# A change to a kernel

A Trainium2 kernel in raw Bass. Each change is traced through the code before it is run; then its result is given, and at the end why.

## The inputs

From the reference program:

~~~python
kernel_name = 'mk_xattn_seq_d1_seqx_r4_c5e457'
~~~

The reference program's inputs, by name, type and shape:

~~~text
x: float32 [4, 512, 512]
ctx_2048: float32 [4, 64, 512]
mask_Bx1xSxS2_ff0: float32 [4, 1, 512, 64]
L0_xattn_Wq: float32 [512, 512]
L0_xattn_bq: float32 [512]
L0_xattn_Wk: float32 [512, 128]
L0_xattn_bk: float32 [128]
L0_xattn_Wv: float32 [512, 128]
L0_xattn_bv: float32 [128]
L0_xattn_Wo: float32 [512, 512]
L0_xattn_bo: float32 [512]
L0_xattn_gamma: float32 [512]
L0_xattn_beta: float32 [512]
~~~

## The kernel

This version passes the check below. Parts that the changes do not touch are left out, as marked.

~~~python
from contextlib import ExitStack
import numpy as np
import concourse.bass as bass
from concourse import mybir
ALU = mybir.AluOpType
ACT = mybir.ActivationFunctionType
AX = mybir.AxisListType
F32 = mybir.dt.float32
F32R = mybir.dt.float32r
BF16 = mybir.dt.bfloat16
P = 128
B, L, S, D = 4, 512, 64, 512
NH, KVH = 32, 8
HD = D // NH
NC = D // P
HPC = NH // NC
KPC = KVH // NC
PAIRS = HPC // 2
GRP = NH // KVH
BLK = 32
NB = L // BLK
EPS = 1e-6
SCALE = 0.25
C_ID, C_HEAD = 0, P
C_HALF = C_HEAD + GRP
C_PART = C_HALF + 2
C_EARLY = C_PART + 1
C_MASK, C_SPREAD = C_EARLY, C_EARLY + P
C_MAX = C_SPREAD + NC * P
C_SUM = C_MAX + PAIRS * P
C_ALL = C_SUM + (NC + 2) * BLK
ITEMS = {
    "lead": ["Q0", "Q1", "Q2"],
    "first": ["Q3", "Q0", "Q1", "Q2", "R0", "R1", "R2", "R3"],
    "loop": ["Q3", "O0", "O1", "Q0", "Q1", "O2", "Q2", "O3", "R0", "R1", "R2", "R3"],
    "last": ["Q3", "O0", "O1", "O2", "O3", "R0", "R1", "R2", "R3"],
}
BEFORE = len(ITEMS["lead"]) + len(ITEMS["first"])
PER_LOOP = len(ITEMS["loop"])
def item(b, name, part):
    at = ITEMS[part].index(name)
    if part == "lead":
        return at
    if part == "first":
        return len(ITEMS["lead"]) + at
    return PER_LOOP * b - PER_LOOP + BEFORE + at
def bank_of(name, part):
    return item(1, name, part) % 2
def cross_attention(nc, x_t, x_n, ctx_t, mask_t, wq, bq, wk, bk, wv, bv, wo, bo, gamma, beta, consts, out):
    with ExitStack() as ctx:
        def sb(name, shape, dt=F32):
            return ctx.enter_context(nc.sbuf_tensor(name, shape, dt))
        def sem(name):
            return ctx.enter_context(nc.semaphore(name))
# ... lines 55 to 63 left out
        gamma_sb = sb("gamma_sb", [P, D])
        beta_sb = sb("beta_sb", [P, D])
# ... lines 66 to 69 left out
        xt_raw = sb("xt_raw", [P, NC, L])
# ... lines 71 to 91 left out
        o_sb = sb("o_sb", [P, NC, L])
# ... lines 93 to 95 left out
        o_hi = sb("o_hi", [P, NC, L], F32R)
        o_lo = sb("o_lo", [P, NC, L], F32R)
# ... lines 98 to 100 left out
        mean_var = sb("mean_var", [P, NC, 2])
        var_eps = sb("var_eps", [P, NC])
        rstd = sb("rstd", [P, NC])
        eps = sb("eps", [P, 1])
        neg_half = sb("neg_half", [P, 1])
        ps_s = ctx.enter_context(nc.psum_tensor("ps_s", [P, PAIRS, L], F32))
        ps_o = ctx.enter_context(nc.psum_tensor("ps_o", [P, L], F32))
        ps_z = ctx.enter_context(nc.psum_tensor("ps_z", [P, L], F32))
        ps_w = ctx.enter_context(nc.psum_tensor("ps_w", [P, 2, L], F32))
# ... lines 110 to 116 left out
        y_dma = [sem(f"y_dma{t}") for t in range(NC)]
# ... lines 118 to 121 left out
        zeroed = sem("zeroed")
# ... lines 123 to 157 left out
        item_done = sem("item_done")
        last_out_done = sem("last_out_done")
        q_read = sem("q_read")
        q_hi_done = sem("q_hi_done")
        norm_done = sem("norm_done")
        o_hi_ready = sem("o_hi_ready")
        o_lo_ready = sem("o_lo_ready")
        end_lo_ready = sem("end_lo_ready")
        res_ready = sem("res_ready")
        resid_done = sem("resid_done")
        stats_done = sem("stats_done")
        mean_done = sem("mean_done")
        gamma_done = sem("gamma_done")
        eps_done = sem("eps_done")
        rstd_done = sem("rstd_done")
        scaled = sem("scaled")
        y_ready = sem("y_ready")
# ... lines 175 to 237 left out
        def _(pe):
# ... lines 239 to 256 left out
            def spread_item(bt, c, bank, free=None, second=0):
                pe.wait_ge(rsum_ready, bt + 1 + second)
                if free:
                    pe.wait_ge(*free)
                sel = const_r[:, C_SPREAD - C_EARLY + c * P:C_SPREAD - C_EARLY + (c + 1) * P]
                mm(ps_w[:, bank, :], sel, rsum_parts[:, second, :], start=True, stop=True).then_inc(item_done, 1)
# ... lines 263 to 268 left out
            def out_item(bt, t, bank, free=None):
                if free:
                    pe.wait_ge(*free)
                pe.wait_ge(o_lo_ready, 4 * bt + 4)
                for c in range(NC):
                    last = out_products(ps_w[:, bank, :], c, t)
                last.then_inc(item_done, 1)
# ... lines 276 to 292 left out
            def shift(b, c):
                if isinstance(b, int) and b == 0 and c == 0:
                    pe.wait_ge(neg_pick_ready, 1)
                pe.wait_ge(max_ready, 4 * b + c + 1)
                for j in range(PAIRS):
                    last = mm(ps_s[:, j, :], neg_pick[:, j * P:(j + 1) * P], max_rows[:],
                              start=False, stop=True, skip_group_check=True)
                    if j % 2 == 1:
                        last.then_inc(shifted, 1)
            def outputs(b, c):
                i = 4 * b + c
                pe.wait_ge(exp_done, 2 * i + 2)
                if not (isinstance(i, int) and i == 0):
                    pe.wait_ge(o_copied, i)
                if c == 0:
                    pe.wait_ge(v_ready, b + 1)
                for j in range(PAIRS):
                    mm(ps_o[BLK * j:BLK * (j + 1), :], v_blk[:, KPC * c + j // 2, :, :], probs[:, c % 2, j, :],
                       start=True, stop=True)
# ... lines 312 to 321 left out
                              probs[:, c % 2, j, :], start=c == 0 or split and c == 3,
                              stop=c == NC - 1 or split and c == 2, skip_group_check=True)
                last.then_inc(pv_done, 1)
            def shift_with_values(b, c, before, split=False):
                last_step = (b, c - 1) if c else (b - 1, NC - 1)
                if before:
                    outputs(*last_step)
                shift(b, c)
                if not before:
                    outputs(*last_step)
                sums(*last_step, split)
            pe.wait_ge(k_in, 2 * 16)
            for k in range(NC):
                last = mm(ps_o[:, 0:B * S], wk_sb[:, k, :], ctx_sb[:, k, :], start=k == 0, stop=k == NC - 1)
            last.then_inc(kt_done, 1)
            def v_item(b):
                if b == 0:
                    pe.wait_ge(v_in, 2 * 16)
                if b == 2:
                    pe.wait_ge(v_copied, 1)
                for k in range(NC):
                    for h in range(2):
                        last = mm(ps_z[h * S:(h + 1) * S, b * P:(b + 1) * P], ctx_sb[:, k, b * S:(b + 1) * S],
                                  wv_sb[:, k, :], start=k == 0, stop=k == NC - 1)
                last.then_inc(v_done, 1)
# ... lines 347 to 365 left out
            def pair_of_steps(b, part):
                tail = part == "loop"
                if part == "lead":
                    v_item(0)
                    v_item(1)
                scores(b + 1, 0)
                q_item(b + 1, 1, bank_of("Q1", part), (resid_done, 4 * b - 2) if tail else None)
                if tail:
                    out_item(b - 1, 2, bank_of("O2", part))
                elif part == "lead":
                    v_item(2)
                if part == "lead":
                    shift(b + 1, 0)
                    v_item(3)
                else:
                    shift_with_values(b + 1, 0, before=not tail)
                scores(b + 1, 1)
                q_item(b + 1, 2, bank_of("Q2", part))
                if tail:
                    out_item(b - 1, 3, bank_of("O3", part), (resid_done, 4 * b - 1))
                if not tail:
                    outputs(b + 1, 0)
                shift(b + 1, 1)
                if tail:
                    outputs(b + 1, 0)
                if part != "lead":
                    spread_item(b, 0, bank_of("R0", part), (q_read, 4 * b + 7) if tail else None)
                sums(b + 1, 0)
                if part != "lead":
                    spread_item(b, 1, bank_of("R1", part), (resid_done, 4 * b) if tail else (q_read, 4 * b + 7))
                    spread_item(b, 2, bank_of("R2", part), (norm_done, 4 * b + 1))
                    spread_item(b, 3, bank_of("R3", part), (norm_done, 4 * b + 2))
            def iteration(b, part):
                tail = part != "first"
                scores(b, 2)
                q_item(b, 3, bank_of("Q3", part), (norm_done, 4 * b - 1) if tail else None)
                if tail:
                    out_item(b - 1, 0, bank_of("O0", part))
                shift_with_values(b, 2, before=not tail)
                scores(b, 3)
                if tail:
                    out_item(b - 1, 1, bank_of("O1", part))
                if part != "last":
                    q_item(b + 1, 0, bank_of("Q0", part), (resid_done, 4 * b - 3) if tail else None)
                else:
                    out_item(b - 1, 2, bank_of("O2", part), (resid_done, 4 * b - 3))
                shift_with_values(b, 3, before=not tail, split=part == "last")
                if part == "last":
                    out_item(b - 1, 3, bank_of("O3", part), (resid_done, 4 * b - 2))
                else:
                    pair_of_steps(b, part)
            pair_of_steps(-1, "lead")
            iteration(0, "first")
# ... lines 419 to 423 left out
            def start_tile(t):
                pe.wait_ge(res_ready, 4 * b + t + 1)
                mm(ps_s[:, t, :], const[:, C_ID:C_ID + P], xt_raw[:, t, :], start=True, stop=False, skip_group_check=True)
            pe.wait_ge(exp_done, 8 * B)
            start_tile(0)
            outputs(b, 3)
            sums(b, 3, split=True)
            spread_item(b, 0, bank_of("R0", "last"), (resid_done, 4 * b - 1))
            spread_item(b, 1, bank_of("R1", "last"), (resid_done, 4 * b))
            start_tile(1)
            spread_item(b, 2, bank_of("R2", "last"), (norm_done, 4 * b + 1))
            start_tile(2)
            start_tile(3)
            for c in range(NC):
                if c in (0, 3):
                    pe.wait_ge(end_lo_ready, 1 + c // 3)
                else:
                    pe.wait_ge(o_lo_ready, 4 * b + c)
                for t in range(NC):
                    last = out_products(ps_s[:, t, :], c, t, first=False)
                    if c == 3:
                        last.then_inc(last_out_done, 1)
                    if c == 2 and t == 0:
                        spread_item(b, 3, bank_of("R3", "last"), (norm_done, 4 * b + 2), second=1)
        @block.scalar
        def _(act):
            act.dma_start(wk_sb[:], wk.rearrange("(k p) n -> p k n", p=P)).then_inc(k_in, 16)
            for k in range(NC):
                act.dma_start(y[:, k, :], wq[k * P:(k + 1) * P, :]).then_inc(y_dma[k], 16)
            go = nc.scalar.activation
            def x_high(b, k):
# ... lines 455 to 460 left out
            def q_high(b, c, n, bank):
                act.wait_ge(item_done, n + 1)
                for h in range(2):
                    r = slice(h * 64, h * 64 + 64)
                    go(q_parts[r, c % 2, h, :], ps_w[r, bank, :], ACT.Identity,
                       bias=bq_sb[r, c:c + 1]).then_inc(q_hi_done, 1)
            def exps(b, c):
                for g in range(2):
                    act.wait_ge(shifted, 2 * (4 * b + c) + g + 1)
                    go(probs[:, c % 2, 2 * g:2 * g + 2, :], ps_s[:, 2 * g:2 * g + 2, :], ACT.Exp).then_inc(exp_done, 1)
            def copy_out(b, c, again):
                act.wait_ge(pv_done, 4 * b + c + 1)
                if again:
                    act.wait_ge(o_lo_ready, 4 * b - 4 + c + 1)
                go(o_sb[:, c, :], ps_o[:], ACT.Copy).then_inc(o_copied, 1)
            def rsum_high(b):
                act.wait_ge(z_read, b + 1)
                go(rsum_hi[:, 0, :], rsum[:, 0, :], ACT.Copy).then_inc(rsum_hi_done, 1)
            def o_high(bt, c):
                act.wait_ge(norm_done, 4 * bt + c + 1)
                go(o_hi[:, c, :], o_sb[:, c, :], ACT.Copy).then_inc(o_hi_ready, 1)
            def scale(bt, t):
                act.wait_ge(gamma_done, 4 * bt + t + 1)
                act.wait_ge(rstd_done, 4 * bt + t + 1)
                go(y[:, t, :], y[:, t, :], ACT.Copy, scale=rstd[:, t:t + 1]).then_inc(scaled, 1)
            act.wait_ge(zeroed, 4)
            go(var_eps[:, 0:1], eps[:], ACT.Exp)
            act.wait_ge(early_in, 16)
            go(pick.rearrange("p (h o d) -> p h o d", h=KVH, d=HD),
               const[:, C_ID:C_ID + P].rearrange("p (h o d) -> p h o d", h=KVH, o=1).broadcast_to([P, KVH, P // HD, HD]),
# ... lines 491 to 506 left out
            def pair_of_steps(b, part):
                tail = part == "loop"
                q_high(b + 1, 1, item(b, "Q1", part), bank_of("Q1", part))
                exps(b + 1, 0)
                if part != "lead":
                    copy_out(b, 3, again=tail)
                if tail:
                    scale(b - 1, 1)
                if part != "lead":
                    rsum_high(b)
                q_high(b + 1, 2, item(b, "Q2", part), bank_of("Q2", part))
                exps(b + 1, 1)
                if part != "lead":
                    o_high(b, 0)
                    o_high(b, 1)
                copy_out(b + 1, 0, again=part != "lead")
                if tail:
                    scale(b - 1, 2)
                if part != "lead":
                    o_high(b, 2)
                    o_high(b, 3)
                if tail:
                    scale(b - 1, 3)
            def iteration(b, part):
                tail = part != "first"
                q_high(b, 3, item(b, "Q3", part), bank_of("Q3", part))
                exps(b, 2)
                copy_out(b, 1, again=tail)
                if part != "last":
                    for k in range(NC):
                        x_high(b + 1, k)
                    act.wait_ge(scores_done, 8 * b + 8)
                    mask_round(b + 1)
                    q_high(b + 1, 0, item(b, "Q0", part), bank_of("Q0", part))
                exps(b, 3)
                copy_out(b, 2, again=tail)
                if tail:
                    scale(b - 1, 0)
                if part == "first":
                    for k in range(NC):
                        act.wait_ge(res_in[k], 16)
                        go(wo_hi[:, k, :], res_x[:, k, :], ACT.Copy).then_inc(wo_hi_ready, 1)
                if part != "last":
                    pair_of_steps(b, part)
            pair_of_steps(-1, "lead")
            iteration(0, "first")
            with act.Fori(1, B - 1) as b:
                iteration(b, "loop")
            iteration(B - 1, "last")
            copy_out(B - 1, 3, again=True)
            for c in range(3):
                o_high(B - 1, c)
            scale(B - 2, 1)
            o_high(B - 1, 3)
            scale(B - 2, 2)
            scale(B - 2, 3)
            for t in range(NC):
                scale(B - 1, t)
        @block.vector
        def _(dve):
            v = nc.vector
            def q_low(b, c, bank):
                for h in range(2):
                    r, o = slice(h * 64, h * 64 + 64), slice(64 - h * 64, 128 - h * 64)
                    dve.wait_ge(q_hi_done, 2 * (4 * b + c) + h + 1)
                    last = v.scalar_tensor_tensor(q_parts[o, c % 2, h, :], ps_w[r, bank, :], bq_sb[r, c:c + 1],
                                                  q_parts[r, c % 2, h, :].bitcast(F32), ALU.add, ALU.subtract)
                last.then_inc(q_read, 1)
# ... lines 575 to 603 left out
            def reciprocals(b, tile=None, chunks=NC, second=0):
                dve.wait_ge(pv_done, 4 * b + chunks)
                if tile:
                    dve.wait_ge(stats_done, 4 * tile[0] + tile[1] + 1)
                v.reciprocal(rsum[:, second, :], ps_z[:]).then_inc(z_read, 1)
                if tile:
                    mean_of(tile[1])
            def round_reciprocals(b, second):
                dve.wait_ge(z_read, b + 1 + second)
                v.tensor_copy(rsum_hi[:, second, :], rsum[:, second, :]).then_inc(rsum_hi_done, 1)
            def split_reciprocals(b, second=0):
                dve.wait_ge(rsum_hi_done, b + 1 + second)
                v.scalar_tensor_tensor(rsum_parts[:, second, :], rsum_hi[:, second, :].bitcast(F32),
                                       const[:, C_PART:C_PART + 1], rsum[:, second, :],
                                       ALU.mult, ALU.add).then_inc(rsum_ready, 1)
            def end_low(b, c):
                dve.wait_ge(o_hi_ready, 4 * b + c + 1)
                v.tensor_tensor(o_lo[:, c, :], o_sb[:, c, :], o_hi[:, c, :].bitcast(F32), ALU.subtract).then_inc(end_lo_ready, 1)
            def normalise(b, c, part, tile=None):
                dve.wait_ge(item_done, item(b, f"R{c}", part) + 1)
                dve.wait_ge(o_copied, 4 * b + c + 1)
                if tile:
                    dve.wait_ge(stats_done, 4 * tile[0] + tile[1] + 1)
                v.tensor_tensor(o_sb[:, c, :], ps_w[:, bank_of(f"R{c}", part), :], o_sb[:, c, :],
                                ALU.mult).then_inc(norm_done, 1)
                if tile:
                    mean_of(tile[1])
            def residual(bt, t, part, tile=None):
                dve.wait_ge(item_done, item(bt + 1, f"O{t}", part) + 1)
                dve.wait_ge(res_ready, 4 * bt + t + 1)
                dve.wait_ge(y_dma[t], 16 * (bt + 1))
                if tile:
                    dve.wait_ge(stats_done, 4 * tile[0] + tile[1] + 1)
                v.tensor_tensor(y[:, t, :], ps_w[:, bank_of(f"O{t}", part), :], res_x[:, t, :], ALU.add).then_inc(resid_done, 1)
                if tile:
                    mean_of(tile[1])
            def statistics(bt, t):
                dve.wait_ge(resid_done, 4 * bt + t + 1)
                v.bn_stats(stats[:, t, :], y[:, t, :]).then_inc(stats_done, 1)
            def mean_of(t):
                v.bn_aggr(mean_var[:, t, :], stats[:, t, :]).then_inc(mean_done, 1)
            def times_gamma(bt, t, src=y):
                dve.wait_ge(mean_done, 4 * bt + t + 1)
                if src is not y:
                    dve.wait_ge(y_dma[t], 16 * (bt + 1))
                v.scalar_tensor_tensor(y[:, t, :], src[:, t, :], mean_var[:, t, 0:1], gamma_sb[:],
                                       ALU.subtract, ALU.mult).then_inc(gamma_done, 1)
            def wq_split(k):
                dve.wait_ge(y_dma[k], 16)
                v.tensor_copy(wq_hi[:, k, :], y[:, k, :]).then_inc(wq_hi_ready, 1)
                dve.wait_ge(wq_hi_ready, k + 1)
# ... lines 655 to 660 left out
            def v_copy(half):
                dve.wait_ge(v_done, 2 * half + 2)
                b = slice(2 * half, 2 * half + 2)
                v.tensor_tensor(v_rows[:, b, :], ps_z[:].rearrange("p (b n) -> p b n", b=B)[:, b, :],
                                bv_sb[:].rearrange("p (o n) -> p o n", o=1).broadcast_to([P, 2, P]), ALU.add).then_inc(v_copied, 1)
# ... lines 666 to 681 left out
            def pair_of_steps(b, part):
                tail = part == "loop"
                if part == "lead":
                    dve.wait_ge(v_in, 2 * 16)
                    v_copy(0)
                maxima(b + 1, 0, (b - 1, 1) if tail else None)
                q_low(b + 1, 1, bank_of("Q1", part))
                if part == "lead":
                    v_copy(1)
                if tail:
                    times_gamma(b - 1, 1)
                    residual(b - 1, 2, part)
                    statistics(b - 1, 2)
                if part != "lead":
                    reciprocals(b, (b - 1, 2) if tail else None)
                maxima(b + 1, 1)
                if part != "lead":
                    split_reciprocals(b)
                q_low(b + 1, 2, bank_of("Q2", part))
                if part != "lead":
                    normalise(b, 0, part)
                if tail:
                    residual(b - 1, 3, part)
                if part != "lead":
                    normalise(b, 1, part)
                if tail:
                    statistics(b - 1, 3)
                    times_gamma(b - 1, 2)
                if part != "lead":
                    normalise(b, 2, part, (b - 1, 3) if tail else None)
                    normalise(b, 3, part)
                if tail:
                    times_gamma(b - 1, 3)
            def iteration(b, part):
                tail = part != "first"
                maxima(b, 2)
                q_low(b, 3, bank_of("Q3", part))
                if tail:
                    residual(b - 1, 0, part)
                    statistics(b - 1, 0)
                maxima(b, 3, (b - 1, 0) if tail else None)
                if part != "last":
                    mask_low(b + 1)
                if tail:
                    residual(b - 1, 1, part)
                    times_gamma(b - 1, 0)
                if part != "last":
                    q_low(b + 1, 0, bank_of("Q0", part))
                if tail:
                    statistics(b - 1, 1)
                if part != "last":
                    pair_of_steps(b, part)
            pair_of_steps(-1, "lead")
            iteration(0, "first")
            with dve.Fori(1, B - 1) as b:
                iteration(b, "loop")
            iteration(B - 1, "last")
            b = B - 1
            reciprocals(b, (b - 1, 1), chunks=3)
            round_reciprocals(b, 0)
            split_reciprocals(b, 0)
            residual(b - 1, 2, "last")
            residual(b - 1, 3, "last")
            normalise(b, 0, "last")
            normalise(b, 1, "last")
            end_low(b, 0)
            reciprocals(b, second=1)
            round_reciprocals(b, 1)
            normalise(b, 2, "last")
            split_reciprocals(b, 1)
            statistics(b - 1, 2)
            times_gamma(b - 1, 1)
            normalise(b, 3, "last", (b - 1, 2))
            statistics(b - 1, 3)
            dve.wait_ge(stats_done, 4 * b)
            end_low(b, 3)
            mean_of(3)
            times_gamma(b - 1, 2)
            times_gamma(b - 1, 3)
            for t in range(NC):
                dve.wait_ge(last_out_done, t + 1)
                if t:
                    dve.wait_ge(stats_done, 4 * b + t)
                v.bn_stats(stats[:, t, :], ps_s[:, t, :]).then_inc(stats_done, 1)
                if t:
                    mean_of(t - 1)
                    times_gamma(b, t - 1, src=ps_s)
            dve.wait_ge(stats_done, 4 * b + 4)
            mean_of(3)
            times_gamma(b, 3, src=ps_s)
            for t in (1, 2, 3):
                dve.wait_ge(scaled, 4 * b + t + 1)
                v.tensor_tensor(y[:, t, :], y[:, t, :], beta_sb[:], ALU.add).then_inc(end_y_ready, 1)
        @block.gpsimd
        def _(pool):
# ... lines 777 to 787 left out
            def v_blocks(b):
                src = v_rows[:, b, :] if isinstance(b, int) else v_rows[:, bass.ds(b, 1), :].rearrange("p o n -> p (o n)")
                half = const[:, C_HALF:C_HALF + 2].rearrange("p (o h r) -> p o h r", o=1, r=1).broadcast_to([P, KVH, 2, HD])
                gp.tensor_tensor(v_blk[:], src.rearrange("p (k o d) -> p k o d", k=KVH, o=1).broadcast_to([P, KVH, 2, HD]),
                                 half, ALU.mult).then_inc(v_ready, 1)
            def x_low(b, k):
                pool.wait_ge(x_hi_ready, 4 * b + k + 1)
                gp.tensor_tensor(x_lo[:, k, :], xt_raw[:, k, :], x_hi[:, k, :].bitcast(F32), ALU.subtract).then_inc(x_lo_ready, 1)
            def o_low(bt, c):
                pool.wait_ge(o_hi_ready, 4 * bt + c + 1)
                gp.tensor_tensor(o_lo[:, c, :], o_sb[:, c, :], o_hi[:, c, :].bitcast(F32), ALU.subtract).then_inc(o_lo_ready, 1)
            def add_bo(bt, t, place=res_x):
                if place is res_x:
                    pool.wait_ge(res_in[t], 16 * (bt + 2))
                else:
                    pool.wait_ge(last_x_in[t], 16)
                gp.tensor_tensor(place[:, t, :], place[:, t, :], bo_sb[:], ALU.add).then_inc(res_ready, 1)
            def inv_std(bt, t):
                m = 4 * bt + t + 1
                pool.wait_ge(mean_done, m)
                gp.tensor_tensor(var_eps[:, t:t + 1], mean_var[:, t, 1:2], eps[:], ALU.add).then_inc(eps_done, 1)
                pool.wait_ge(eps_done, m)
                gp.tensor_tensor(rstd[:, t:t + 1], var_eps[:, t:t + 1], neg_half[:], ALU.pow).then_inc(rstd_done, 1)
            def add_beta(bt, t):
                pool.wait_ge(scaled, 4 * bt + t + 1)
                gp.tensor_tensor(y[:, t, :], y[:, t, :], beta_sb[:], ALU.add).then_inc(y_ready, 1)
            gp.memset(max_cols[:], 0.0).then_inc(zeroed, 1)
            gp.memset(oth_max[:], 0.0).then_inc(zeroed, 1)
            gp.memset(eps[:], EPS).then_inc(zeroed, 1)
            gp.memset(neg_half[:], -0.5).then_inc(zeroed, 1)
            for k in range(NC):
                x_low(0, k)
            pool.wait_ge(early_in, 16)
            for c in range(NC):
                if c % 2 == 0:
                    pool.wait_ge(rep_copied_a, 1 + c // 2)
                    pool.wait_ge(rep_copied_d, 1 + c // 2)
                if c == 2:
                    pool.wait_ge(v_copied, 1)
                    v_blocks(0)
                k_blocks(0, c)
            pool.wait_ge(v_copied, 2)
            pool.wait_ge(zeroed, 4)
            pool.wait_ge(vec_in, 3 * 16)
            def blocks(b, c):
                pool.wait_ge(scores_done, 8 * b + 2 * c + 2)
                k_blocks(b + 1, c)
            def pair_of_steps(b, part):
                tail = part == "loop"
                blocks(b, 2)
                if tail:
                    inv_std(b - 1, 1)
                    add_beta(b - 1, 1)
                pool.wait_ge(pv_done, 4 * b + 4)
                v_blocks(b + 1)
                if tail:
                    inv_std(b - 1, 2)
                blocks(b, 3)
                o_low(b, 0)
                if tail:
                    inv_std(b - 1, 3)
                for c in range(1, NC):
                    o_low(b, c)
                if tail:
                    add_beta(b - 1, 2)
                    add_beta(b - 1, 3)
            def iteration(b, part):
                tail = part != "first"
                if tail:
                    add_bo(b - 1, 0)
                    add_bo(b - 1, 1)
                if part != "last":
                    blocks(b, 0)
                if part != "last":
                    for k in range(NC):
                        x_low(b + 1, k)
                    blocks(b, 1)
                if tail:
                    add_bo(b - 1, 2)
                    add_bo(b - 1, 3)
                    inv_std(b - 1, 0)
                if part == "last":
                    for t in range(NC):
                        add_bo(b, t, xt_raw)
                if tail:
                    add_beta(b - 1, 0)
                else:
                    for k in range(NC):
                        pool.wait_ge(wo_hi_ready, k + 1)
                        gp.tensor_tensor(wo_lo[:, k, :], res_x[:, k, :], wo_hi[:, k, :].bitcast(F32),
                                         ALU.subtract).then_inc(wo_lo_ready, 1)
                if part != "last":
                    pair_of_steps(b, part)
            iteration(0, "first")
            with pool.Fori(1, B - 1) as b:
                iteration(b, "loop")
            iteration(B - 1, "last")
            b = B - 1
            inv_std(b - 1, 1)
            o_low(b, 1)
            o_low(b, 2)
            inv_std(b - 1, 2)
            inv_std(b - 1, 3)
            for t in (1, 2, 3):
                add_beta(b - 1, t)
            inv_std(b, 0)
            inv_std(b, 1)
            add_beta(b, 0)
# ... lines 896 to 905 left out
    for part in range(2):
# ... lines 907 to 927 left out
def kernel(x, ctx_2048, mask_Bx1xSxS2_ff0, L0_xattn_Wq, L0_xattn_bq, L0_xattn_Wk, L0_xattn_bk, L0_xattn_Wv,
# ... lines 929 to 951 left out
    args = {name: nc.dram_tensor(name, a.shape, mybir.dt.from_np(a.dtype), kind="ExternalInput").ap()
            for name, a in arrays.items()}
    out = nc.dram_tensor("out", (B * L, D), F32, kind="ExternalOutput").ap()
# ... lines 955 to 958 left out
~~~

## The check

Each version is built for the chip and then run in the instruction-level simulator with its race detector on. The run must end, and the outputs must be finite and agree with the reference within bounds. A version can fail by a data race, a semaphore race, a deadlock, NaN or inf, wrong values, a read of memory that it has not written, or a refusal by the build. The simulator fills memory that was never written with NaN and refuses most reads of bytes that still belong to an earlier tile. The race detector takes semaphore waits and drains, with what follows from them, as order. Queue order serves between TensorE's matmuls and transposes, except in the row-tile case below; on another engine it does not order a compute instruction's write after an earlier compute instruction's read, whatever the distance. It also counts as data races, when nothing orders them, two engines on one PSUM bank and 32-partition quadrant, reads included; two matmuls from different row tiles of one tiling mode into one bank and quadrant; and two Pool instructions in which different Q7 cores both read or both write the same 16 partitions, the cores being counted from each operand's start partition. A wait on an engine's compute instruction covers its earlier compute instructions. Most reads of SBUF or PSUM bytes last written under another tensor's name are refused, padding included.

## Change 1, to the kernel above

~~~diff
--- before.py
+++ after.py
@@ -31,9 +31,9 @@
 C_ALL = C_SUM + (NC + 2) * BLK
 ITEMS = {
     "lead": ["Q0", "Q1", "Q2"],
-    "first": ["Q3", "Q0", "Q1", "Q2", "R0", "R1", "R2", "R3"],
-    "loop": ["Q3", "O0", "O1", "Q0", "Q1", "O2", "Q2", "O3", "R0", "R1", "R2", "R3"],
-    "last": ["Q3", "O0", "O1", "O2", "O3", "R0", "R1", "R2", "R3"],
+    "first": ["Q3", "Q0", "Q1", "Q2", "R0", "R1", "R2"],
+    "loop": ["P3", "Q3", "O0", "Q0", "Q1", "O1", "Q2", "O2", "O3", "R0", "R1", "R2"],
+    "last": ["P3", "Q3", "O0", "O1", "O2", "R0", "O3", "R1", "R2", "R3"],
 }
 BEFORE = len(ITEMS["lead"]) + len(ITEMS["first"])
 PER_LOOP = len(ITEMS["loop"])
@@ -101,8 +101,11 @@
         mean_var = sb("mean_var", [P, NC, 2])
         var_eps = sb("var_eps", [P, NC])
         rstd = sb("rstd", [P, NC])
+        mean_rstd = sb("mean_rstd", [P, NC])
+        neg_shift = sb("neg_shift", [P, NC])
         eps = sb("eps", [P, 1])
         neg_half = sb("neg_half", [P, 1])
+        neg_one = sb("neg_one", [P, 1])
         ps_s = ctx.enter_context(nc.psum_tensor("ps_s", [P, PAIRS, L], F32))
         ps_o = ctx.enter_context(nc.psum_tensor("ps_o", [P, L], F32))
         ps_z = ctx.enter_context(nc.psum_tensor("ps_z", [P, L], F32))
@@ -162,12 +165,14 @@
         norm_done = sem("norm_done")
         o_hi_ready = sem("o_hi_ready")
         o_lo_ready = sem("o_lo_ready")
-        end_lo_ready = sem("end_lo_ready")
         res_ready = sem("res_ready")
         resid_done = sem("resid_done")
         stats_done = sem("stats_done")
         mean_done = sem("mean_done")
         gamma_done = sem("gamma_done")
+        product_done = sem("product_done")
+        shift_done = sem("shift_done")
+        gamma_mul = sem("gamma_mul")
         eps_done = sem("eps_done")
         rstd_done = sem("rstd_done")
         scaled = sem("scaled")
@@ -322,14 +327,6 @@
                               probs[:, c % 2, j, :], start=c == 0 or split and c == 3,
                               stop=c == NC - 1 or split and c == 2, skip_group_check=True)
                 last.then_inc(pv_done, 1)
-            def shift_with_values(b, c, before, split=False):
-                last_step = (b, c - 1) if c else (b - 1, NC - 1)
-                if before:
-                    outputs(*last_step)
-                shift(b, c)
-                if not before:
-                    outputs(*last_step)
-                sums(*last_step, split)
             pe.wait_ge(k_in, 2 * 16)
             for k in range(NC):
                 last = mm(ps_o[:, 0:B * S], wk_sb[:, k, :], ctx_sb[:, k, :], start=k == 0, stop=k == NC - 1)
@@ -369,50 +366,59 @@
                     v_item(0)
                     v_item(1)
                 scores(b + 1, 0)
-                q_item(b + 1, 1, bank_of("Q1", part), (resid_done, 4 * b - 2) if tail else None)
-                if tail:
-                    out_item(b - 1, 2, bank_of("O2", part))
+                q_item(b + 1, 1, bank_of("Q1", part), (resid_done, 4 * b - 3) if tail else None)
+                if tail:
+                    out_item(b - 1, 1, bank_of("O1", part))
                 elif part == "lead":
                     v_item(2)
+                else:
+                    outputs(b, 3)
+                shift(b + 1, 0)
+                if tail:
+                    outputs(b, 3)
                 if part == "lead":
-                    shift(b + 1, 0)
                     v_item(3)
                 else:
-                    shift_with_values(b + 1, 0, before=not tail)
+                    sums(b, 3)
                 scores(b + 1, 1)
                 q_item(b + 1, 2, bank_of("Q2", part))
                 if tail:
-                    out_item(b - 1, 3, bank_of("O3", part), (resid_done, 4 * b - 1))
-                if not tail:
+                    out_item(b - 1, 2, bank_of("O2", part), (resid_done, 4 * b - 2))
+                else:
                     outputs(b + 1, 0)
                 shift(b + 1, 1)
                 if tail:
                     outputs(b + 1, 0)
+                    out_item(b - 1, 3, bank_of("O3", part), (q_read, 4 * b + 7))
                 if part != "lead":
-                    spread_item(b, 0, bank_of("R0", part), (q_read, 4 * b + 7) if tail else None)
+                    spread_item(b, 0, bank_of("R0", part), (resid_done, 4 * b - 1) if tail else None)
                 sums(b + 1, 0)
                 if part != "lead":
                     spread_item(b, 1, bank_of("R1", part), (resid_done, 4 * b) if tail else (q_read, 4 * b + 7))
                     spread_item(b, 2, bank_of("R2", part), (norm_done, 4 * b + 1))
-                    spread_item(b, 3, bank_of("R3", part), (norm_done, 4 * b + 2))
             def iteration(b, part):
                 tail = part != "first"
                 scores(b, 2)
+                if tail:
+                    spread_item(b - 1, 3, bank_of("P3", part), (norm_done, 4 * b - 2))
                 q_item(b, 3, bank_of("Q3", part), (norm_done, 4 * b - 1) if tail else None)
+                outputs(b, 1)
+                shift(b, 2)
+                sums(b, 1)
+                scores(b, 3)
                 if tail:
                     out_item(b - 1, 0, bank_of("O0", part))
-                shift_with_values(b, 2, before=not tail)
-                scores(b, 3)
-                if tail:
+                if part == "last":
                     out_item(b - 1, 1, bank_of("O1", part))
+                else:
+                    q_item(b + 1, 0, bank_of("Q0", part))
+                if not tail:
+                    outputs(b, 2)
+                shift(b, 3)
+                if tail:
+                    outputs(b, 2)
+                sums(b, 2, split=part == "last")
                 if part != "last":
-                    q_item(b + 1, 0, bank_of("Q0", part), (resid_done, 4 * b - 3) if tail else None)
-                else:
-                    out_item(b - 1, 2, bank_of("O2", part), (resid_done, 4 * b - 3))
-                shift_with_values(b, 3, before=not tail, split=part == "last")
-                if part == "last":
-                    out_item(b - 1, 3, bank_of("O3", part), (resid_done, 4 * b - 2))
-                else:
                     pair_of_steps(b, part)
             pair_of_steps(-1, "lead")
             iteration(0, "first")
@@ -424,26 +430,24 @@
             def start_tile(t):
                 pe.wait_ge(res_ready, 4 * b + t + 1)
                 mm(ps_s[:, t, :], const[:, C_ID:C_ID + P], xt_raw[:, t, :], start=True, stop=False, skip_group_check=True)
+            out_item(b - 1, 2, bank_of("O2", "last"), (resid_done, 4 * b - 3))
             pe.wait_ge(exp_done, 8 * B)
             start_tile(0)
             outputs(b, 3)
             sums(b, 3, split=True)
-            spread_item(b, 0, bank_of("R0", "last"), (resid_done, 4 * b - 1))
-            spread_item(b, 1, bank_of("R1", "last"), (resid_done, 4 * b))
-            start_tile(1)
-            spread_item(b, 2, bank_of("R2", "last"), (norm_done, 4 * b + 1))
-            start_tile(2)
-            start_tile(3)
+            spread_item(b, 0, bank_of("R0", "last"), (resid_done, 4 * b - 2))
+            out_item(b - 1, 3, bank_of("O3", "last"), (resid_done, 4 * b - 1))
+            spread_item(b, 1, bank_of("R1", "last"), (norm_done, 4 * b + 1))
+            for t in (1, 2, 3):
+                start_tile(t)
+            spread_item(b, 2, bank_of("R2", "last"), (resid_done, 4 * b))
             for c in range(NC):
-                if c in (0, 3):
-                    pe.wait_ge(end_lo_ready, 1 + c // 3)
-                else:
-                    pe.wait_ge(o_lo_ready, 4 * b + c)
+                pe.wait_ge(o_lo_ready, 4 * b + c + 1)
                 for t in range(NC):
                     last = out_products(ps_s[:, t, :], c, t, first=False)
                     if c == 3:
                         last.then_inc(last_out_done, 1)
-                    if c == 2 and t == 0:
+                    if c == 1 and t == 0:
                         spread_item(b, 3, bank_of("R3", "last"), (norm_done, 4 * b + 2), second=1)
         @block.scalar
         def _(act):
@@ -479,8 +483,12 @@
             def o_high(bt, c):
                 act.wait_ge(norm_done, 4 * bt + c + 1)
                 go(o_hi[:, c, :], o_sb[:, c, :], ACT.Copy).then_inc(o_hi_ready, 1)
+            def standardise(bt, t):
+                act.wait_ge(shift_done, 4 * bt + t + 1)
+                go(y[:, t, :], y[:, t, :], ACT.Identity, scale=rstd[:, t:t + 1],
+                   bias=neg_shift[:, t:t + 1]).then_inc(scaled, 1)
             def scale(bt, t):
-                act.wait_ge(gamma_done, 4 * bt + t + 1)
+                act.wait_ge(gamma_done, t + 1)
                 act.wait_ge(rstd_done, 4 * bt + t + 1)
                 go(y[:, t, :], y[:, t, :], ACT.Copy, scale=rstd[:, t:t + 1]).then_inc(scaled, 1)
             act.wait_ge(zeroed, 4)
@@ -511,26 +519,28 @@
                 if part != "lead":
                     copy_out(b, 3, again=tail)
                 if tail:
-                    scale(b - 1, 1)
+                    standardise(b - 1, 0)
                 if part != "lead":
                     rsum_high(b)
                 q_high(b + 1, 2, item(b, "Q2", part), bank_of("Q2", part))
                 exps(b + 1, 1)
+                if tail:
+                    standardise(b - 1, 1)
                 if part != "lead":
                     o_high(b, 0)
                     o_high(b, 1)
                 copy_out(b + 1, 0, again=part != "lead")
-                if tail:
-                    scale(b - 1, 2)
                 if part != "lead":
                     o_high(b, 2)
-                    o_high(b, 3)
-                if tail:
-                    scale(b - 1, 3)
+                if tail:
+                    standardise(b - 1, 2)
+                    standardise(b - 1, 3)
             def iteration(b, part):
                 tail = part != "first"
                 q_high(b, 3, item(b, "Q3", part), bank_of("Q3", part))
                 exps(b, 2)
+                if tail:
+                    o_high(b - 1, 3)
                 copy_out(b, 1, again=tail)
                 if part != "last":
                     for k in range(NC):
@@ -540,8 +550,6 @@
                     q_high(b + 1, 0, item(b, "Q0", part), bank_of("Q0", part))
                 exps(b, 3)
                 copy_out(b, 2, again=tail)
-                if tail:
-                    scale(b - 1, 0)
                 if part == "first":
                     for k in range(NC):
                         act.wait_ge(res_in[k], 16)
@@ -553,13 +561,14 @@
             with act.Fori(1, B - 1) as b:
                 iteration(b, "loop")
             iteration(B - 1, "last")
+            standardise(B - 2, 0)
             copy_out(B - 1, 3, again=True)
-            for c in range(3):
+            standardise(B - 2, 1)
+            act.wait_ge(item_done, item(B - 1, "O3", "last") + 1)
+            for c in range(NC):
                 o_high(B - 1, c)
-            scale(B - 2, 1)
-            o_high(B - 1, 3)
-            scale(B - 2, 2)
-            scale(B - 2, 3)
+            standardise(B - 2, 2)
+            standardise(B - 2, 3)
             for t in range(NC):
                 scale(B - 1, t)
         @block.vector
@@ -616,15 +625,14 @@
                 v.scalar_tensor_tensor(rsum_parts[:, second, :], rsum_hi[:, second, :].bitcast(F32),
                                        const[:, C_PART:C_PART + 1], rsum[:, second, :],
                                        ALU.mult, ALU.add).then_inc(rsum_ready, 1)
-            def end_low(b, c):
-                dve.wait_ge(o_hi_ready, 4 * b + c + 1)
-                v.tensor_tensor(o_lo[:, c, :], o_sb[:, c, :], o_hi[:, c, :].bitcast(F32), ALU.subtract).then_inc(end_lo_ready, 1)
-            def normalise(b, c, part, tile=None):
-                dve.wait_ge(item_done, item(b, f"R{c}", part) + 1)
+            def normalise(b, c, part, tile=None, own=False):
+                n, bank = (item(b + 1, "P3", part), bank_of("P3", part)) if c == 3 and not own else \
+                    (item(b, f"R{c}", part), bank_of(f"R{c}", part))
+                dve.wait_ge(item_done, n + 1)
                 dve.wait_ge(o_copied, 4 * b + c + 1)
                 if tile:
                     dve.wait_ge(stats_done, 4 * tile[0] + tile[1] + 1)
-                v.tensor_tensor(o_sb[:, c, :], ps_w[:, bank_of(f"R{c}", part), :], o_sb[:, c, :],
+                v.tensor_tensor(o_sb[:, c, :], ps_w[:, bank, :], o_sb[:, c, :],
                                 ALU.mult).then_inc(norm_done, 1)
                 if tile:
                     mean_of(tile[1])
@@ -642,11 +650,10 @@
                 v.bn_stats(stats[:, t, :], y[:, t, :]).then_inc(stats_done, 1)
             def mean_of(t):
                 v.bn_aggr(mean_var[:, t, :], stats[:, t, :]).then_inc(mean_done, 1)
-            def times_gamma(bt, t, src=y):
+            def times_gamma(bt, t):
                 dve.wait_ge(mean_done, 4 * bt + t + 1)
-                if src is not y:
-                    dve.wait_ge(y_dma[t], 16 * (bt + 1))
-                v.scalar_tensor_tensor(y[:, t, :], src[:, t, :], mean_var[:, t, 0:1], gamma_sb[:],
+                dve.wait_ge(y_dma[t], 16 * (bt + 1))
+                v.scalar_tensor_tensor(y[:, t, :], ps_s[:, t, :], mean_var[:, t, 0:1], gamma_sb[:],
                                        ALU.subtract, ALU.mult).then_inc(gamma_done, 1)
             def wq_split(k):
                 dve.wait_ge(y_dma[k], 16)
@@ -684,51 +691,44 @@
                 if part == "lead":
                     dve.wait_ge(v_in, 2 * 16)
                     v_copy(0)
-                maxima(b + 1, 0, (b - 1, 1) if tail else None)
+                maxima(b + 1, 0, (b - 1, 0) if tail else None)
                 q_low(b + 1, 1, bank_of("Q1", part))
                 if part == "lead":
                     v_copy(1)
                 if tail:
-                    times_gamma(b - 1, 1)
+                    residual(b - 1, 1, part)
+                    statistics(b - 1, 1)
+                if part != "lead":
+                    reciprocals(b, (b - 1, 1) if tail else None)
+                maxima(b + 1, 1)
+                q_low(b + 1, 2, bank_of("Q2", part))
+                if part != "lead":
+                    split_reciprocals(b)
+                if tail:
                     residual(b - 1, 2, part)
                     statistics(b - 1, 2)
-                if part != "lead":
-                    reciprocals(b, (b - 1, 2) if tail else None)
-                maxima(b + 1, 1)
-                if part != "lead":
-                    split_reciprocals(b)
-                q_low(b + 1, 2, bank_of("Q2", part))
+                    residual(b - 1, 3, part, (b - 1, 2))
                 if part != "lead":
                     normalise(b, 0, part)
                 if tail:
-                    residual(b - 1, 3, part)
+                    statistics(b - 1, 3)
                 if part != "lead":
                     normalise(b, 1, part)
-                if tail:
-                    statistics(b - 1, 3)
-                    times_gamma(b - 1, 2)
-                if part != "lead":
                     normalise(b, 2, part, (b - 1, 3) if tail else None)
-                    normalise(b, 3, part)
-                if tail:
-                    times_gamma(b - 1, 3)
             def iteration(b, part):
                 tail = part != "first"
                 maxima(b, 2)
+                if tail:
+                    normalise(b - 1, 3, part)
                 q_low(b, 3, bank_of("Q3", part))
+                maxima(b, 3)
                 if tail:
                     residual(b - 1, 0, part)
-                    statistics(b - 1, 0)
-                maxima(b, 3, (b - 1, 0) if tail else None)
                 if part != "last":
                     mask_low(b + 1)
-                if tail:
-                    residual(b - 1, 1, part)
-                    times_gamma(b - 1, 0)
-                if part != "last":
                     q_low(b + 1, 0, bank_of("Q0", part))
                 if tail:
-                    statistics(b - 1, 1)
+                    statistics(b - 1, 0)
                 if part != "last":
                     pair_of_steps(b, part)
             pair_of_steps(-1, "lead")
@@ -737,27 +737,22 @@
                 iteration(b, "loop")
             iteration(B - 1, "last")
             b = B - 1
+            residual(b - 1, 1, "last", (b - 1, 0))
+            statistics(b - 1, 1)
             reciprocals(b, (b - 1, 1), chunks=3)
             round_reciprocals(b, 0)
             split_reciprocals(b, 0)
             residual(b - 1, 2, "last")
-            residual(b - 1, 3, "last")
             normalise(b, 0, "last")
-            normalise(b, 1, "last")
-            end_low(b, 0)
             reciprocals(b, second=1)
             round_reciprocals(b, 1)
-            normalise(b, 2, "last")
+            residual(b - 1, 3, "last")
+            normalise(b, 1, "last")
             split_reciprocals(b, 1)
             statistics(b - 1, 2)
-            times_gamma(b - 1, 1)
-            normalise(b, 3, "last", (b - 1, 2))
+            normalise(b, 2, "last", (b - 1, 2))
             statistics(b - 1, 3)
-            dve.wait_ge(stats_done, 4 * b)
-            end_low(b, 3)
-            mean_of(3)
-            times_gamma(b - 1, 2)
-            times_gamma(b - 1, 3)
+            normalise(b, 3, "last", (b - 1, 3), own=True)
             for t in range(NC):
                 dve.wait_ge(last_out_done, t + 1)
                 if t:
@@ -765,10 +760,10 @@
                 v.bn_stats(stats[:, t, :], ps_s[:, t, :]).then_inc(stats_done, 1)
                 if t:
                     mean_of(t - 1)
-                    times_gamma(b, t - 1, src=ps_s)
+                    times_gamma(b, t - 1)
             dve.wait_ge(stats_done, 4 * b + 4)
             mean_of(3)
-            times_gamma(b, 3, src=ps_s)
+            times_gamma(b, 3)
             for t in (1, 2, 3):
                 dve.wait_ge(scaled, 4 * b + t + 1)
                 v.tensor_tensor(y[:, t, :], y[:, t, :], beta_sb[:], ALU.add).then_inc(end_y_ready, 1)
@@ -808,6 +803,19 @@
                 gp.tensor_tensor(var_eps[:, t:t + 1], mean_var[:, t, 1:2], eps[:], ALU.add).then_inc(eps_done, 1)
                 pool.wait_ge(eps_done, m)
                 gp.tensor_tensor(rstd[:, t:t + 1], var_eps[:, t:t + 1], neg_half[:], ALU.pow).then_inc(rstd_done, 1)
+            def moments(bt, t):
+                m = 4 * bt + t + 1
+                inv_std(bt, t)
+                pool.wait_ge(rstd_done, m)
+                gp.tensor_tensor(mean_rstd[:, t:t + 1], mean_var[:, t, 0:1], rstd[:, t:t + 1], ALU.mult).then_inc(product_done, 1)
+                pool.wait_ge(product_done, m)
+                gp.tensor_tensor(neg_shift[:, t:t + 1], mean_rstd[:, t:t + 1], neg_one[:], ALU.mult).then_inc(shift_done, 1)
+            def gamma_beta(bt, t):
+                m = 4 * bt + t + 1
+                pool.wait_ge(scaled, m)
+                gp.tensor_tensor(y[:, t, :], y[:, t, :], gamma_sb[:], ALU.mult).then_inc(gamma_mul, 1)
+                pool.wait_ge(gamma_mul, m)
+                gp.tensor_tensor(y[:, t, :], y[:, t, :], beta_sb[:], ALU.add).then_inc(y_ready, 1)
             def add_beta(bt, t):
                 pool.wait_ge(scaled, 4 * bt + t + 1)
                 gp.tensor_tensor(y[:, t, :], y[:, t, :], beta_sb[:], ALU.add).then_inc(y_ready, 1)
@@ -815,6 +823,7 @@
             gp.memset(oth_max[:], 0.0).then_inc(zeroed, 1)
             gp.memset(eps[:], EPS).then_inc(zeroed, 1)
             gp.memset(neg_half[:], -0.5).then_inc(zeroed, 1)
+            gp.memset(neg_one[:], -1.0).then_inc(zeroed, 1)
             for k in range(NC):
                 x_low(0, k)
             pool.wait_ge(early_in, 16)
@@ -827,7 +836,7 @@
                     v_blocks(0)
                 k_blocks(0, c)
             pool.wait_ge(v_copied, 2)
-            pool.wait_ge(zeroed, 4)
+            pool.wait_ge(zeroed, 5)
             pool.wait_ge(vec_in, 3 * 16)
             def blocks(b, c):
                 pool.wait_ge(scores_done, 8 * b + 2 * c + 2)
@@ -836,60 +845,65 @@
                 tail = part == "loop"
                 blocks(b, 2)
                 if tail:
-                    inv_std(b - 1, 1)
-                    add_beta(b - 1, 1)
+                    moments(b - 1, 0)
+                    gamma_beta(b - 1, 0)
                 pool.wait_ge(pv_done, 4 * b + 4)
                 v_blocks(b + 1)
                 if tail:
-                    inv_std(b - 1, 2)
+                    moments(b - 1, 1)
                 blocks(b, 3)
+                if tail:
+                    gamma_beta(b - 1, 1)
+                    moments(b - 1, 2)
                 o_low(b, 0)
-                if tail:
-                    inv_std(b - 1, 3)
-                for c in range(1, NC):
-                    o_low(b, c)
-                if tail:
-                    add_beta(b - 1, 2)
-                    add_beta(b - 1, 3)
+                o_low(b, 1)
+                if tail:
+                    moments(b - 1, 3)
+                o_low(b, 2)
+                if tail:
+                    gamma_beta(b - 1, 2)
+                    gamma_beta(b - 1, 3)
             def iteration(b, part):
                 tail = part != "first"
                 if tail:
                     add_bo(b - 1, 0)
-                    add_bo(b - 1, 1)
                 if part != "last":
                     blocks(b, 0)
+                if tail:
+                    o_low(b - 1, 3)
                 if part != "last":
                     for k in range(NC):
                         x_low(b + 1, k)
                     blocks(b, 1)
                 if tail:
-                    add_bo(b - 1, 2)
-                    add_bo(b - 1, 3)
-                    inv_std(b - 1, 0)
-                if part == "last":
-                    for t in range(NC):
-                        add_bo(b, t, xt_raw)
-                if tail:
-                    add_beta(b - 1, 0)
+                    for t in (1, 2, 3):
+                        add_bo(b - 1, t)
                 else:
                     for k in range(NC):
                         pool.wait_ge(wo_hi_ready, k + 1)
                         gp.tensor_tensor(wo_lo[:, k, :], res_x[:, k, :], wo_hi[:, k, :].bitcast(F32),
                                          ALU.subtract).then_inc(wo_lo_ready, 1)
-                if part != "last":
+                if part == "last":
+                    for t in range(NC):
+                        add_bo(b, t, xt_raw)
+                else:
                     pair_of_steps(b, part)
             iteration(0, "first")
             with pool.Fori(1, B - 1) as b:
                 iteration(b, "loop")
             iteration(B - 1, "last")
             b = B - 1
-            inv_std(b - 1, 1)
+            moments(b - 1, 0)
+            moments(b - 1, 1)
+            gamma_beta(b - 1, 0)
+            o_low(b, 0)
             o_low(b, 1)
+            moments(b - 1, 2)
             o_low(b, 2)
-            inv_std(b - 1, 2)
-            inv_std(b - 1, 3)
+            moments(b - 1, 3)
+            o_low(b, 3)
             for t in (1, 2, 3):
-                add_beta(b - 1, t)
+                gamma_beta(b - 1, t)
             inv_std(b, 0)
             inv_std(b, 1)
             add_beta(b, 0)
~~~

### Trace

1. Hunks in diff order.
 - `ITEMS`: "first" loses R3, "loop" and "last" gain P3 (the deferred R3 of the previous batch), O items move; `ps_w` banks and every `item_done` value change.
 - SBUF: `mean_rstd`, `neg_shift`, `neg_one` added. Semaphores: `end_lo_ready` out; `product_done`, `shift_done`, `gamma_mul` in.
 - PE: `shift_with_values` unrolled, items reordered, new free waits, new tail.
 - ACT: `standardise` replaces `scale` for all but the last batch, where `gamma_done` now counts from t+1; `o_high(.,3)` deferred; an `item_done` wait precedes the final `o_high`.
 - DVE: `end_low` gone, `normalise` 3 reads P3, `times_gamma` only reads `ps_s`, order changed.
 - Pool: `moments`, `gamma_beta`, fifth memset, `o_low(.,3)` deferred, tail rewritten.

2. Numbering. BEFORE = 3+7 = 10, PER_LOOP = 12. First: Q3 3, Q0 4, Q1 5, Q2 6, R0 7, R1 8, R2 9. Loop b=1: P3 10, Q3 11, O0 12, Q0 13, Q1 14, O1 15, Q2 16, O2 17, O3 18, R0 19, R1 20, R2 21; b=2 is 22 to 33. Last: P3 34, Q3 35, O0 36, O1 37, O2 38, R0 39, O3 40, R1 41, R2 42, R3 43. PE issues in exactly that order in each part, and BEFORE and PER_LOOP are even, so bank parity holds on all trips.

3. Is each `ps_w` bank free when rewritten? Loop trip b:
 - P3 follows R1(b-1): `norm_done` 4b-2. Q3 follows R2: 4b-1.
 - O0 follows P3 with no `free`, but waits `o_lo_ready` 4b, which comes from `o_low(b-1,3)`, `o_high`, then `norm_done` 4b, the reader of P3.
 - Q1 follows O0: `resid_done` 4b-3. O2 follows O1: 4b-2. O3 follows Q2: `q_read` 4b+7. R0 follows O2: 4b-1. R1 follows O3: 4b. R2 follows R0: `norm_done` 4b+1.
 - Q0 follows Q3, O1 follows Q0, Q2 follows Q1, each placed after the `scores` call that consumes that q. The wait inside `scores` is left out; it needs both halves of `q_parts`, the second of which is written by the `ps_w` reader `q_low`. Q2 had this form already.

4. Same question in the last part, b=3. O1(37) follows Q3 after `scores(3,3)`; O2 waits 9 (O0 read); R0 waits 10 (O1); O3 waits 11 (O2); R1 waits `norm_done` 13 (R0); R2 waits `resid_done` 12 (O3); R3 waits `norm_done` 14 (R1). In "first", R0 follows Q1 after `scores(1,1)`, R1 waits `q_read` 7 and R2 waits `norm_done` 1. All readers match.

5. Does deferred P3 lose its `rsum_parts`? `split_reciprocals(b)` rewrites slot 0 in iteration b. DVE earlier ran `normalise(b-1,3)`, waiting for P3's `item_done`, so the PE read is complete. The old split's read of `rsum` is also behind that, through `rsum_ready`. `sums(b+1,0)` still stands behind R0's `rsum_ready` wait, hence behind the read of `ps_z`.

6. Can `o_hi` or `o_lo` be overwritten while O3 still reads? In the loop `o_high(b,0)` needs `norm_done` 4b+1, which needs R0, issued after O3. In the last part R0 precedes O3, so that chain breaks; `act.wait_ge(item_done, item(B - 1, "O3", "last") + 1)` waits for 41 and restores it. Pool's `o_low` follows `o_hi_ready`, so `o_lo` is covered too. `copy_out(b,3)` waits `o_lo_ready` 4b before replacing `o_sb[:,3]`.

7. Softmax buffers with the unrolled order: exps(b,2) refills `probs` half 0 after shift(b,2), and PE did outputs and sums(b,0) before it; exps(b+1,1) follows sums(b,3). Lead still gives v_item(2), shift, v_item(3). `ps_o` rewrites keep the `o_copied` wait.

8. Statistics hazards. DVE mean order in the loop is 0 (maxima, body left out), 1 (reciprocals), 2 (residual 3), 3 (normalise 2), each with its `stats_done` wait. Rewriting `stats`, `mean_var`, `rstd` or `neg_shift` of tile t for the next batch follows `residual`'s `y_dma[t]` wait, behind the store, `gamma_beta`, `scaled`, `shift_done` and `moments`.

9. The last batch skips `residual`, so is `mean_var` rewritten while Pool reads it? `last_out_done` needs `o_lo_ready` 16, from `o_low(3,3)`, and Pool issues `moments(2,0..3)` before that. The wait covers earlier Pool work, and through `mean_done` 12 also DVE's old reads of `stats`. Before `inv_std(3,0)`, Pool has waited `scaled` up to 12 in `gamma_beta`, so ACT's reads of `rstd` are over; its own reads are covered by the `rstd_done` and `product_done` waits.

10. New operands. `neg_one` is memset, and Pool waits `zeroed` 5 before use. ACT's wait of 4 still reaches the fourth in-order memset, after `eps`. `gamma_sb` is now read by Pool behind `vec_in` 3*16; the loads on that semaphore are not printed. ACT Identity with [P,1] scale and bias in SBUF is legal: the Trainium skill gives func(scale * in + bias) with per-partition pointers. y*rstd - mean*rstd, times gamma, plus beta, is the same result. Both in-place Pool passes are separated by `gamma_mul`. `scaled`, `shift_done` and `y_ready` count tiles in order; `gamma_done` is 1..4 in the last batch, matching `t + 1`.

11. Deadlock, loop trip. ACT `standardise(b-1,0)` needs `moments(b-1,0)`, which needs mean 0 from `maxima(b+1,0)`, dependent on PE scores already issued. Pool's `gamma_beta(b-1,1)` needs `standardise` 1 after exps(b+1,1), hence shift(b+1,1), hence O2, `resid_done` 4b-2 and `maxima(b+1,1)`: none needs later Pool work. outputs(b+1,0) needs `v_blocks(b+1)`, issued earlier. `moments(b-1,2)` needs residual 3, so O3 and `q_read` 4b+7, which DVE produces first. `copy_out(b+1,0)` needs `o_low(b,0)`, behind those moments, and sums(b+1,0), after R0: reachable. `moments(b-1,3)` needs R2, which needs only `norm_done` 4b+1.

12. Deadlock, tail. DVE residual(2,1) needs O1, issued. The first reciprocals need `pv_done` 15. O2 needs resid 9, R0 resid 10, O3 resid 11 from residual(2,2) before normalise(3,0). `moments(2,2)` gets mean 2 at normalise(3,2), needing R2 and resid 12. R3 needs `o_lo_ready` 14 and `rsum_ready` 5, both before normalise(3,3). `moments(2,3)` gets mean 3 there, before `o_low(3,3)`. No cycle.

13. Added space is three tiny tensors and a net two semaphores; totals are not printed. Left-out `store`, `load_next` and `tails` keep their counts as far as visible.

14. Forecast: pass. The riskiest access is the last batch's `o_high` over `o_hi` while O3 may still read it; ACT's new `item_done` wait for O3 closes it. Residual doubt lies in left-out waits such as `vec_in` and those in `maxima`.

Verdict before the run: it passes the check (chance of passing: 82 in 100).

### Result

The version passed the check.

## Why change 1 passed

A near version failed with a data race:

~~~text
RaceCondition: Single-core race (core 0)
WRITE(o_hi) without proper synchronization with prior op READ(o_hi) which is PE instruction #776, but this WRITE is only synchronized with PE instructions through #774.
Prior Instruction I-1048 :  PE Matmult out=[dt.float32@ps_w_set:[[1024, 128], [1, 512]]] in=[dt.float32r@wo_lo_set:[[2048, 128], [1, 512]], dt.float32r@o_hi_set+384:[[2048, 128], [1, 128]]] start_tensor_calc=False stop_tensor_calc=False tile_size=(128, 128) tile_position=(0, 0) 
[cut]
~~~

From that version to this one:

~~~diff
--- before.py
+++ after.py
@@ -565,4 +565,5 @@
             copy_out(B - 1, 3, again=True)
             standardise(B - 2, 1)
+            act.wait_ge(item_done, item(B - 1, "O3", "last") + 1)
             for c in range(NC):
                 o_high(B - 1, c)
~~~

The easiest place to break is the last part, where "R0" now stands before "O3" in `ITEMS`, and the PE tail issues `spread_item(b, 0, ...)` before `out_item(b - 1, 3, ...)`. `o_high(B - 1, 0)` waits for `norm_done` 13. That comes from `normalise(b, 0, "last")`, which waits for `item_done` 40, the completion of R0. O3 is item 40 and completes at count 41, so `norm_done` 13 says nothing about it, while O3 still reads `o_hi` of batch 2.

The line that keeps this right is `act.wait_ge(item_done, item(B - 1, "O3", "last") + 1)`, a wait for 41. It is the only line the near version lacks. There the message gives a write of `o_hi` synchronised with PE only through #774, and a prior read by PE #776, a matmul into `ps_w` reading `o_hi_set+384`. That offset fits chunk 0, t = 3, so O3. The message does not name the writer; it is likely `o_high(B - 1, 0)`.

The old order issued O3 before R0, so the wait behind R0 covered O3. The loop keeps that order. The deciding rule comes from the check's text: semaphore waits and what follows from them give order, and a wait on a compute instruction covers that engine's earlier compute instructions, not later ones. `o_low` follows `o_hi_ready`, so `o_lo` is protected as well.

On a chip. No chip run of this version is shown, and a pass in the simulator leaves that open.

The trace in hindsight. The forecast was right, and step 6 decided it: R0 precedes O3 in the last part, and the wait for 41 restores the chain. The recounted item numbers (34 to 43 in the last part) and the bank waits of steps 2 to 4 hold.

Step 1 says that every `item_done` value changes, which is false: the lead items, Q3 to R2 of "first" (3 to 9) and, in the loop, Q3, O0, O3 and R0 to R2 (11, 12 and 18 to 21 at b=1), among others, keep their numbers. Step 2 counts them afresh, so nothing later rests on it.

Step 11 is false in one place: R2 "needs only `norm_done` 4b+1". `spread_item` also waits for `rsum_ready` b+1, and R2 is queued behind R1's `resid_done` 4b. Both are met, so the finding stands.

Steps 3 and 4 lean on the left-out `scores`, step 8 on `maxima` and the store, and step 10 on the loads behind `vec_in`. The pass settles for the simulator the doubts about those waits and about space in step 13.

To carry over. When matmul items are reordered on the tensor queue, recheck each buffer whose rewrite was ordered only through a later item's semaphore. If the reader now follows that item, the writer needs a wait that covers the reader, such as one on the reader's own count.
